# Rescheduling of the attention phase: new places for projection, normalisation and router tasks, K projected before V, and a reworked prologue

A Trainium2 kernel in raw Bass, reviewed for correctness before it was run.

## The reference

~~~python
import numpy as np
import jax
import jax.numpy as jnp
def _softmax(x, axis=-1):
    return jax.nn.softmax(x, axis=axis)
def _gelu(x):
    return jax.nn.gelu(x, approximate=True)
def _silu(x):
    return jax.nn.silu(x)
def _sigmoid(x):
    return jax.nn.sigmoid(x)
def _layernorm(x, axis=-1, eps=1e-05):
    m = jnp.mean(x, axis=axis, keepdims=True)
    v = jnp.var(x, axis=axis, keepdims=True)
    return (x - m) / jnp.sqrt(v + eps)
def _scatter_add(tgt, idx, src, axis=0):
    return tgt.at[idx].add(src)
def _segment_sum(src, seg, n):
    return jax.ops.segment_sum(src, seg, n)
kernel_name = 'mk_seq_preln_d1_jaxref_r4_6d8ef3'
def setup_inputs(seed: int=0):
    np.random.seed(seed)
    _w = jnp.asarray
    def _L0_attn_setup():
        import jax, jax.numpy as jnp
        import numpy as np
        D_MODEL = 512
        N_QUERY = 4
        N_HEAD = 8
        D_HEAD = D_MODEL // (N_QUERY * N_HEAD)
        D_KV = D_HEAD * N_HEAD
        BATCH, SEQ = (2, 512)
        key = jax.random.key(seed)
        ks = jax.random.split(key, 5)
        w_scale = 1.0 / np.sqrt(D_MODEL).astype(np.float32)
        x = jax.random.normal(ks[0], (BATCH, SEQ, D_MODEL), jnp.float32)
        Wq = jax.random.normal(ks[1], (D_MODEL, D_MODEL), jnp.float32) * w_scale
        Wk = jax.random.normal(ks[2], (D_KV, D_MODEL), jnp.float32) * w_scale
        Wv = jax.random.normal(ks[3], (D_KV, D_MODEL), jnp.float32) * w_scale
        memory = jax.random.normal(ks[4], (D_KV, D_KV), jnp.float32) * 0.02
        memory_norm = jnp.ones((D_KV, 1), jnp.float32)
        memory_weight = jnp.ones((1,), jnp.float32)
        return dict(x=x, Wq=Wq, Wk=Wk, Wv=Wv, memory=memory, memory_norm=memory_norm, memory_weight=memory_weight)
    _L0_attn_in = _L0_attn_setup()
    def _L0_ffn_setup():
        import jax, jax.numpy as jnp
        import numpy as np
        TOP_K = 4
        ROUTED_SCALE = 1.0
        NORM_TOPK = True
        B, S, H = (1, 512, 512)
        E, I = (16, 192)
        IS = 192
        key = jax.random.key(seed)
        ks = jax.random.split(key, 8)
        s = 0.02
        return {'hidden_states': jax.random.normal(ks[0], (B, S, H), jnp.float32), 'router_w': jax.random.normal(ks[1], (E, H), jnp.float32) * s, 'e_bias': jax.random.normal(ks[2], (E,), jnp.float32) * s, 'gate_up_proj': jax.random.normal(ks[3], (E, 2 * I, H), jnp.float32) * s, 'down_proj': jax.random.normal(ks[4], (E, H, I), jnp.float32) * s, 'shared_gate_w': jax.random.normal(ks[5], (IS, H), jnp.float32) * s, 'shared_up_w': jax.random.normal(ks[6], (IS, H), jnp.float32) * s, 'shared_down_w': jax.random.normal(ks[7], (H, IS), jnp.float32) * s}
    _L0_ffn_in = _L0_ffn_setup()
    _d = {'L0_attn_x': _L0_attn_in['x'], 'L0_attn_Wq': _L0_attn_in['Wq'], 'L0_attn_Wk': _L0_attn_in['Wk'], 'L0_attn_Wv': _L0_attn_in['Wv'], 'L0_attn_memory': _L0_attn_in['memory'], 'L0_attn_memory_norm': _L0_attn_in['memory_norm'], 'L0_attn_memory_weight': _L0_attn_in['memory_weight'], 'L0_ffn_router_w': _L0_ffn_in['router_w'], 'L0_ffn_e_bias': _L0_ffn_in['e_bias'], 'L0_ffn_gate_up_proj': _L0_ffn_in['gate_up_proj'], 'L0_ffn_down_proj': _L0_ffn_in['down_proj'], 'L0_ffn_shared_gate_w': _L0_ffn_in['shared_gate_w'], 'L0_ffn_shared_up_w': _L0_ffn_in['shared_up_w'], 'L0_ffn_shared_down_w': _L0_ffn_in['shared_down_w']}
    _x0 = _d['L0_attn_x']
    _d['L0_attn_x'] = jax.random.normal(jax.random.fold_in(jax.random.key(seed), 1), (8, 512, 512), dtype=_x0.dtype)
    del _x0
    return _d
def reference(L0_attn_x, L0_attn_Wq, L0_attn_Wk, L0_attn_Wv, L0_attn_memory, L0_attn_memory_norm, L0_attn_memory_weight, L0_ffn_router_w, L0_ffn_e_bias, L0_ffn_gate_up_proj, L0_ffn_down_proj, L0_ffn_shared_gate_w, L0_ffn_shared_up_w, L0_ffn_shared_down_w):
    def _L0_attn_ref(x, Wq, Wk, Wv, memory, memory_norm, memory_weight):
        import jax, jax.numpy as jnp
        import numpy as np
        D_MODEL = 512
        N_QUERY = 4
        N_HEAD = 8
        D_HEAD = D_MODEL // (N_QUERY * N_HEAD)
        D_KV = D_HEAD * N_HEAD
        BATCH, SEQ = (2, 512)
        b, s, d = x.shape
        q = x @ Wq.T
        k = x @ Wk.T
        v = x @ Wv.T
        qh = q.reshape(b, s, N_QUERY, N_HEAD, D_HEAD)
        kh = k.reshape(b, s, N_HEAD, D_HEAD)
        vh = v.reshape(b, s, N_HEAD, D_HEAD)
        scale = np.float32(1.0 / np.sqrt(np.float32(D_HEAD)))
        scores = jnp.einsum('bsqhd,bthd->bqhst', qh, kh) * scale
        probs = jax.nn.softmax(scores, axis=-1)
        a_dot = jnp.einsum('bqhst,bthd->bsqhd', probs, vh)
        a_dot = a_dot.reshape(b, s, N_QUERY * N_HEAD, D_HEAD)
        sigma_q = jax.nn.elu(q.reshape(b, s, N_QUERY, D_KV))
        a_mem = sigma_q @ memory / (sigma_q @ memory_norm)
        a_mem = a_mem.reshape(b, s, N_QUERY * N_HEAD, D_HEAD)
        w = jax.nn.sigmoid(memory_weight)
        out = a_dot * (1.0 - w) + a_mem * w
        return out.reshape(b, s, D_MODEL)
    def _L0_ffn_ref(hidden_states, router_w, e_bias, gate_up_proj, down_proj, shared_gate_w, shared_up_w, shared_down_w):
        import jax, jax.numpy as jnp
        import numpy as np
        TOP_K = 4
        ROUTED_SCALE = 1.0
        NORM_TOPK = True
        B, S, H = (1, 512, 512)
        E, I = (16, 192)
        IS = 192
        orig_shape = hidden_states.shape
        x = hidden_states.reshape(-1, orig_shape[-1])
        T = x.shape[0]
        scores = jax.nn.sigmoid(x @ router_w.T)
        _, topk_idx = jax.lax.top_k(scores + e_bias[None, :], TOP_K)
        topk_w = jnp.take_along_axis(scores, topk_idx, axis=1)
        if NORM_TOPK:
            topk_w = topk_w / (topk_w.sum(axis=-1, keepdims=True) + 1e-20)
        topk_w = topk_w * ROUTED_SCALE
        combine = jnp.zeros((T, E), x.dtype).at[jnp.arange(T)[:, None], topk_idx].add(topk_w)
        def step(acc, xs):
            gu_w, d_w, c = xs
            gu = x @ gu_w.T
            g, u = jnp.split(gu, 2, axis=1)
            y = jax.nn.silu(g) * u @ d_w.T
            return (acc + c[:, None] * y, None)
        routed, _ = jax.lax.scan(step, jnp.zeros_like(x), (gate_up_proj, down_proj, combine.T))
        shared = jax.nn.silu(x @ shared_gate_w.T) * (x @ shared_up_w.T) @ shared_down_w.T
        return (routed + shared).reshape(orig_shape)
    x = L0_attn_x
    x = x + _L0_attn_ref(_layernorm(x, axis=-1), L0_attn_Wq, L0_attn_Wk, L0_attn_Wv, L0_attn_memory, L0_attn_memory_norm, L0_attn_memory_weight)
    x = x + _L0_ffn_ref(_layernorm(x, axis=-1), L0_ffn_router_w, L0_ffn_e_bias, L0_ffn_gate_up_proj, L0_ffn_down_proj, L0_ffn_shared_gate_w, L0_ffn_shared_up_w, L0_ffn_shared_down_w)
    return x
_drawn_inputs = setup_inputs
def setup_inputs(seed=0):
    import zlib
    import numpy as np
    out = dict(_drawn_inputs(seed))
    spreads = {'L0_attn_memory_norm': (1.0, 0.2)}
    factors = {'L0_ffn_router_w': 4.583,
     'L0_ffn_e_bias': 8.0,
     'L0_ffn_gate_up_proj': 3.954,
     'L0_ffn_down_proj': 3.957,
     'L0_ffn_shared_gate_w': 3.002,
     'L0_ffn_shared_up_w': 2.937,
     'L0_ffn_shared_down_w': 2.939}
    for name, (base, spread) in spreads.items():
        noise = np.random.default_rng([zlib.crc32(name.encode()), seed]).standard_normal(out[name].shape)
        drawn = base * np.exp(spread * noise) if base else spread * noise
        out[name] = jnp.asarray(drawn.astype(out[name].dtype))
    for name, factor in factors.items():
        out[name] = (out[name] * factor).astype(out[name].dtype)
    return out
~~~

## The kernel before

This version passed the check below.

Parts that the change does not touch are left out, as marked.

~~~python
from contextlib import ExitStack
import numpy as np
import concourse.bass as bass
from concourse import mybir
ALU = mybir.AluOpType
ACT = mybir.ActivationFunctionType
F32 = mybir.dt.float32
BF16 = mybir.dt.bfloat16
U32 = mybir.dt.uint32
I32 = mybir.dt.int32
AX_X = mybir.AxisListType.X
P = 128
D = 512
DC = D // P
SEQ = 512
NQ = 4
NH = 8
DH = 16
UT = 256
EPS = 1e-5
E = 16
K = 4
I = 192
IR = I - P
EARLY = 16
PARTS = 3
RW = 529
CW = D
TOK = D + E
ROWS = 6 * DH
MROWS = 2
MEM = 3
SCALE = 1.0 / float(np.sqrt(np.float32(DH)))
# ... lines 34 to 36 left out
def attention(nc, T, io, shared, keep, scratch):
    x, wq, wk, wv, memory, memory_norm, memory_weight, router_w, e_bias = io
    NU = T // UT
    ctx = ExitStack()
    def sb(name, shape, dt=F32):
        return ctx.enter_context(nc.sbuf_tensor(name, shape, dt))
    def sem(name):
        return ctx.enter_context(nc.semaphore(name))
# ... lines 45 to 96 left out
    ps_max = ctx.enter_context(nc.psum_tensor("ps_max", [P, 2, 2, SEQ], F32))
    ps_exp = ctx.enter_context(nc.psum_tensor("ps_exp", [P, 2, SEQ], F32))
    ps_pv = ctx.enter_context(nc.psum_tensor("ps_pv", [P, SEQ], F32))
    ps_misc = ctx.enter_context(nc.psum_tensor("ps_misc", [P, SEQ], F32))
# ... lines 101 to 174 left out
    QK_DMAS = NH * 16
    STAGED = 9 * 16
    ROUTER = 13
    SLOTS = 6
    NB = NU
    PHASES = [(0, None, None, 2), (2, 0, None, 1), (3, 1, None, 2), (5, 3, 0, 1), (6, 4, 1, NU - 7), (NU - 1, NB - 3, NU - 6, 1),
              (None, NB - 2, NU - 5, 1), (None, NB - 1, NU - 4, 1), (None, NB, NU - 3, 1), (None, None, NU - 2, 2)]
    def phases(eng, body, first, last):
        for a0, b0, c0, repeats in PHASES:
            if b0 is None:
                first() if c0 is None else last()
            elif repeats == 1:
                body(a0, b0, c0)
            else:
                with eng.Fori(0, repeats) as r:
                    body(*(None if i is None else r + i for i in (a0, b0, c0)))
    def heads_of(b):
        return [(k, 4 * b + k) for k in range(4)]
    PLACES = 32
    APART_A, APART_C = 26, 10
    MEM_ROUNDS = [[(0, 0), (0, 1), (0, 2)], [(0, 3), (1, 0), (1, 1)], [(1, 2), (1, 3)]]
    def schedule(of_a, of_next, of_c):
        def at(place):
            for table, p in ((of_a, place), (of_next, place - PLACES), (of_c, place)):
                for task in table.get(p, []):
                    task()
        return at
    def next_of(a):
        return None if a is None or (isinstance(a, int) and a == NU - 1) else a + 1
    def ends(tables, apart):
        for p in range(-PLACES, PLACES + apart * (len(tables) - 1)):
            for n, table in enumerate(tables):
                for task in table.get(p - apart * n, []):
                    task()
    def early(table):
        return {p: tasks for p, tasks in table.items() if p < 0}
    def prologue(of_a):
        ends([of_a(0), of_a(1), early(of_a(2))], APART_A)
    def epilogue(of_c):
        ends([of_c(NU - 2), of_c(NU - 1)], APART_C)
    def xn2_of(c):
        return keep["last_rows"] if isinstance(c, int) and c == NU - 1 else xn2
    def runs(g, lo, hi):
        return lo <= g < hi if isinstance(g, int) else True
    NG = 4 * NB
    block = ctx.enter_context(nc.Block())
    @block.sync
    def _(sp):
        def wait(s, n):
            sp.wait_ge(s, n)
            sp.sem_inc(s_spg, 1)
        def store_xm(a):
            wait(s_am, MEM * a + MEM)
            sp.dma_start(XM[bass.ds(a, 1)].rearrange("o t p d -> (o p) t d"), am[:]).then_inc(s_xmst, 16)
        def load_x(a):
            rows = x.rearrange("(u t p) d -> p u t d", p=P, t=2)
            sp.dma_start(x_sb[:, bass.ds(a % 2, 1)], rows[:, bass.ds(a, 1), :, :]).then_inc(s_x, 16)
        def stage_head(b, k, g):
# ... lines 233 to 241 left out
            for to, part in enumerate((0, 0, 0, 1, 1, 2)):
                sp.dma_start(ks[to * DH:(to + 1) * DH, k], kk[part * DH:(part + 1) * DH]).then_inc(s_stage[k], 16)
        def loads(a, b, c):
            if c is not None:
# ... lines 246 to 254 left out
        def next_x(a):
            if next_of(a) is not None:
                if not (isinstance(a, int) and a == 0):
                    wait(s_am, MEM * a)
                load_x(a + 1)
        def store_x2(c):
            wait(s_x2, 2 * c + 2)
            sp.dma_start(X2[bass.ds(c, 1)].rearrange("o t p d -> (o p) t d"), x2[:]).then_inc(s_x2st, 16)
        def store_xn2(c):
            wait(s_xn2, 2 * c + 2)
            sp.dma_start(XN2[bass.ds(c, 1)].rearrange("o t p d -> (o p) t d"), xn2_of(c)[:, :, 0:D]).then_inc(s_x2st, 16)
        def body(a, b, c):
            for k, g in heads_of(b):
                if runs(g, 0, NG):
                    stage_head(b, k, g)
                if k == 0:
                    loads(a, b, c)
                if k == 1:
                    next_x(a)
                if k == 2 and c is not None:
                    store_x2(c)
                    store_xn2(c)
        def first():
            next_x(0)
            next_x(1)
            store_xm(0)
        def last():
# ... lines 282 to 290 left out
        sp.dma_start(gate[:, 0:1], memory_weight.partition_broadcast(P)).then_inc(s_const, 16)
        sp.dma_start(w_sb[:, :, 0:D], wq).then_inc(s_w, 16)
        sp.dma_start(w_sb[:, :, D:D + P], wk).then_inc(s_w, 16)
        sp.dma_start(w_sb[:, :, D + P:], wv).then_inc(s_w, 16)
        sp.dma_start(mem_sb[:, 0:P], memory).then_inc(s_w, 16)
        sp.dma_start(mem_sb[:, P:P + 1], memory_norm).then_inc(s_w, 16)
        sp.dma_start(rw_sb[:], router_w).then_inc(s_eb, 16)
        sp.dma_start(eb_sb[:], e_bias.partition_broadcast(P)).then_inc(s_eb, 16)
# ... lines 299 to 302 left out
        sp.wait_ge(s_ws, 48)
        sp.wait_ge(s_x2st, 32 * NU)
    @block.gpsimd
    def _(pool):
# ... lines 307 to 317 left out
        def clear_sums():
            wait(s_zero, 1)
            wait(s_w, 16 * 5)
            late = SUM[1][EARLY * P:T].rearrange("(t p) d -> p t d", p=P)
            pool.dma_start(late, zero[:, 0:D].unsqueeze(1).to_broadcast([P, T // P - EARLY, D])).then_inc(s_clear, 16)
            for to in range(2):
                pool.dma_start(SUM[to][T:T + P], zero[:, 0:D]).then_inc(s_clear, 16)
        def rstd(u, mv_, rs_, ready, steps, done):
            wait(ready, 2 * u + 2)
            var = mv_[:, :, 1]
# ... lines 328 to 338 left out
        def split(a, chunk):
            wait(s_qf, 3 * a + 2 + chunk)
            if chunk == 0 and not (isinstance(a, int) and a == 0):
                wait(s_qk, QK_DMAS * a)
            of = slice(2, NQ + 1) if chunk == 0 else slice(0, 2)
            copy(parts[:, of, 0], qf[:, of]).then_inc(s_split, 1)
            wait(s_split, 6 * a + 3 * chunk + 1)
            pool.tensor_tensor(rest[:, of], qf[:, of], parts[:, of, 0], ALU.subtract).then_inc(s_split, 1)
            wait(s_split, 6 * a + 3 * chunk + 2)
            copy(parts[:, of, 1], rest[:, of]).then_inc(s_split, 1)
            wait(s_split, 6 * a + 3 * chunk + 3)
            pool.tensor_tensor(parts[:, of, 2], rest[:, of], parts[:, of, 1], ALU.subtract).then_inc(s_parts, 1)
        def store_split(a):
            wait(s_parts, 2 * a + 2)
            for h in range(NH):
                dst = QK[bass.ds(2 * (a // 2) + h // 4, 1), h % 4].rearrange("o q (s d) t -> (o d) (q s) t", d=DH)
                pool.dma_start(dst[:, :, bass.ds((a % 2) * UT, UT)],
                               parts[h * DH:(h + 1) * DH].rearrange("p q s t -> p (q s) t")).then_inc(s_qk, 16)
        def elu(a):
            wait(s_eq, a + 1)
            pool.tensor_scalar(sg[:], sg[:], 1.0, -1.0, ALU.min, ALU.add).then_inc(s_eq1, 1)
# ... lines 360 to 366 left out
        def scatter(c):
            wait(s_slot, c + 1)
            wait(s_xn2, 2 * c + 2)
            for t in range(2):
                for j in range(K):
                    at = slot_now[:, t, j:j + 1]
                    pool.indirect_dma_start(XS, bass.IndirectOffsetOnAxis(ap=at, axis=0), xn2_of(c)[:, t],
                                             None).then_inc(s_sct, 16)
        def of_a(a):
            if a is None:
                return {}
            return {-10: [lambda: rstd(a, mv, rs, s_mv, s_rst, s_rstd)],
                    10: [lambda: split(a, 0)], 16: [lambda: split(a, 1), lambda: elu(a), lambda: store_split(a)]}
        def of_c(c):
            if c is None:
                return {}
            of = {10: [lambda: rstd(c, mv2, rs2, s_mv2, s_rst2, s_rstd2)]}
            if not (isinstance(c, int) and c == NU - 1):
                of[31] = [lambda: scatter(c)]
            return of
        def body(a, b, c):
            at = schedule(of_a(a), of_a(next_of(a)), of_c(c))
            for k, g in heads_of(b):
                for p in range(8):
                    if p == 1 and runs(g, 0, NG):
                        stage_v(b, k, g)
                    at(8 * k + p)
        clear_sums()
        phases(pool, body, lambda: prologue(of_a), lambda: epilogue(of_c))
        pool.wait_ge(s_sct, (NU - 1) * 2 * K * 16)
        pool.wait_ge(s_clear, 16 * 3)
    @block.scalar
    def _(act):
        act.wait_ge(s_const, 16 * 5)
        act.activation(gate[:, 1:2], gate[:, 0:1], ACT.Exp, scale=-1.0).then_inc(s_gate, 1)
        def of_a(a):
            if a is None:
                return {}
            def xnT_out(t):
                act.wait_ge(s_xnTp, 2 * a + t + 1)
                act.activation(xnT[:, :, t * P:(t + 1) * P], ps_misc[:, :].rearrange("p (c t) -> p c t", c=DC),
                               ACT.Copy).then_inc(s_xnT, 1)
            def v_out():
                act.wait_ge(s_proj, 4 * a + 1)
                act.activation(v_all[:, bass.ds(2 * a, 2)], ps_misc[:, 0:UT].rearrange("p (t f) -> p t f", t=2),
                               ACT.Copy, scale=gate[:, 3:4]).then_inc(s_v, 1)
            def q_out(j):
                act.wait_ge(s_proj, 4 * a + (4, 2)[j])
                if j == 1 and not (isinstance(a, int) and a == 0):
                    act.wait_ge(s_parts, 2 * a)
                    act.wait_ge(s_sig, a)
                act.activation(qf[:, 2 * j:2 * j + 2], ps_misc[:, :].rearrange("p (q t) -> p q t", q=2),
                               ACT.Copy).then_inc(s_qf, 1)
            def k_out():
                act.wait_ge(s_proj, 4 * a + 3)
                act.activation(qf[:, NQ], ps_misc[:, 0:UT], ACT.Copy).then_inc(s_qf, 1)
            def exp_q():
                act.wait_ge(s_qf, 3 * a + 3)
                act.activation(sg[:], qf[:, 0:NQ], ACT.Exp).then_inc(s_eq, 1)
            return {-4: [lambda: xnT_out(0)], -2: [lambda: xnT_out(1)], 1: [v_out], 7: [lambda: q_out(1)], 9: [k_out],
                    15: [lambda: q_out(0)], 16: [exp_q]}
        def of_c(c):
            if c is None:
                return {}
            def xn2T_out(t):
                act.wait_ge(s_xn2Tp, 2 * c + t + 1)
                act.activation(xn2T[:, :, t * P:(t + 1) * P], ps_misc[:, :].rearrange("p (c t) -> p c t", c=DC),
                               ACT.Copy).then_inc(s_xn2T, 1)
            def exp_logits():
                act.wait_ge(s_lg, c + 1)
                act.activation(rt[:, 0], ps_misc[:, 0:2 * E].rearrange("p (t e) -> p t e", t=2), ACT.Exp,
                               scale=-1.0).then_inc(s_el, 1)
            return {16: [lambda: xn2T_out(0)], 20: [lambda: xn2T_out(1)], 25: [exp_logits]}
        def body(a, b, c):
            at = schedule(of_a(a), of_a(next_of(a)), of_c(c))
            def exps(g, s, qs_):
                for q in qs_:
                    n = 16 * g + 4 * s + q - 32
                    act.wait_ge(s_sc, n + 1)
                    if q == 0 and not (isinstance(g, int) and g < 3):
                        act.wait_ge(s_pv, 4 * g + s - 11)
                    act.activation(prob[:, s, q], ps_exp[:, q % 2], ACT.Exp, scale=SCALE).then_inc(s_exp, 1)
# ... lines 449 to 459 left out
            def max_rows(g, k):
                act.wait_ge(s_mT, g)
                for part in range(MROWS):
                    act.dma_start(qs[ROWS + part:ROWS + part + 1, (k + 3) % 4].rearrange("p q (s j) -> p (q s) j", j=P),
                                  mT[16 * part:16 * part + 16, (k + 1) % 2]).then_inc(s_mrow[(k + 3) % 4], 16)
            for k, g in heads_of(b):
                for s in range(4):
                    for half_ in range(2):
                        p = 2 * s + half_
                        if runs(g, 2, NG + 2):
                            exps(g, s, (2 * half_, 2 * half_ + 1))
                        if p == 0 and runs(g, 3, NG + 3):
                            oT_out(g)
                        if p == 4 and runs(g, 1, NG + 1):
                            max_rows(g, k)
                        at(8 * k + p)
                        if p == 3 and runs(g, 1, NG + 1):
                            mT_out(g, k)
        phases(act, body, lambda: prologue(of_a), lambda: epilogue(of_c))
    @block.vector
    def _(dve):
        dve.memset(ones[:], 1.0).then_inc(s_cst, 1)
        dve.memset(ks[ROWS:ROWS + 32, :, :], 1.0).then_inc(s_cst, 1)
        dve.memset(cnt[:], 0.0).then_inc(s_cst, 1)
        dve.wait_ge(s_gate, 1)
        dve.tensor_scalar(gate[:, 2:3], gate[:, 1:2], 1.0, None, ALU.add).then_inc(s_gate, 1)
# ... lines 486 to 499 left out
        dve.sem_inc(s_misc, 1)
        dve.wait_ge(s_w, 16 * 5)
        dve.tensor_scalar(mem_sb[:, 0:P], mem_sb[:, 0:P], gate[:, 1:2], None, ALU.mult).then_inc(s_memw, 1)
        def gated(s, n):
# ... lines 504 to 509 left out
        def of_a(a):
            if a is None:
                return {}
            def x_of(t):
                return x_sb[:, bass.ds(a % 2, 1), t].rearrange("p o d -> p (o d)")
            def a_stats(t):
                gated(s_x, 16 * a + 16)
                stats_of(a, t, x_of(t), stats, mv, s_bn, s_mv)
            def a_norm(t):
                dve.wait_ge(s_rstd, a + 1)
                if not (isinstance(a, int) and a == 0):
                    dve.wait_ge(s_xnTp, 2 * a)
                dve.tensor_scalar(xn[:, t], x_of(t), mv[:, t, 0:1], rs[:, 3, t:t + 1], ALU.subtract, ALU.mult).then_inc(s_xn, 1)
            def elu():
                dve.wait_ge(s_eq1, a + 1)
                if not (isinstance(a, int) and a == 0):
                    dve.wait_ge(s_amp, MEM * a)
                dve.tensor_tensor(sig[:], qf[:, 0:NQ], sg[:], ALU.max).then_inc(s_sig, 1)
            def mem_out(n):
                pieces = MEM_ROUNDS[n]
                dve.wait_ge(s_amp, MEM * a + n + 1)
                sums_ = ps_misc[:, 0:len(pieces) * (P + 1)].rearrange("p (i f) -> p i f", f=P + 1)
                dve.reciprocal(rn[:, n % 2, 0:len(pieces)].unsqueeze(2), sums_[:, :, P:P + 1]).then_inc(s_rn, 1)
                dve.wait_ge(s_rn, MEM * a + n + 1)
                if n == 0 and not (isinstance(a, int) and a == 0):
                    dve.wait_ge(s_xmst, 16 * a)
                for i, (t, q) in enumerate(pieces):
                    f = slice(q * P, (q + 1) * P)
                    last = dve.scalar_tensor_tensor(am[:, t, f], sums_[:, i, 0:P], rn[:, n % 2, i:i + 1], x_of(t)[:, f],
                                                    ALU.mult, ALU.add)
                last.then_inc(s_am, 1)
            return {-16: [lambda: a_stats(0)], -14: [lambda: a_stats(1)], -7: [lambda: a_norm(0)], -6: [lambda: a_norm(1)], 20: [elu], 21: [lambda: mem_out(0)], 23: [lambda: mem_out(1)],
                    31: [lambda: mem_out(2)]}
        def of_c(c):
            if c is None:
                return {}
            def c_residual(t):
                dve.wait_ge(s_xml, 16 * c + 16)
                dve.wait_ge(s_o, 8 * (c // 2) + 8)
                if not (isinstance(c, int) and c == 0):
                    dve.wait_ge(s_x2st, 32 * c)
                for hf in range(2):
# ... lines 552 to 556 left out
                last.then_inc(s_x2, 1)
            def c_stats(t):
                gated(s_x2, 2 * c + t + 1)
                stats_of(c, t, x2[:, t], stats2, mv2, s_bn2, s_mv2)
            def c_norm(t):
                if not (isinstance(c, int) and c in (0, NU - 1)):
                    dve.wait_ge(s_sct, 2 * K * 16 * c)
                    dve.wait_ge(s_xn2Tp, 2 * c)
                dve.wait_ge(s_rstd2, c + 1)
                dve.tensor_scalar(xn2_of(c)[:, t, 0:D], x2[:, t], mv2[:, t, 0:1], rs2[:, 3, t:t + 1], ALU.subtract,
                                  ALU.mult).then_inc(s_xn2, 1)
            def link(ins, n):
                ins.then_inc(s_rt, 1)
                gated(s_rt, ROUTER * c + n)
            def router():
                if isinstance(c, int) and c == 0:
                    dve.wait_ge(s_eb, 48)
# ... lines 574 to 576 left out
                link(dve.tensor_tensor(rt[:, 2], rt[:, 1], eb_sb[:, :].unsqueeze(1).to_broadcast([P, 2, E]), ALU.add), 3)
            def best():
                for t in range(2):
                    link(dve.max(top8[:, t], rt[:, 2, t]), 4 + t)
                for t in range(2):
                    link(dve.max_index(idx8[:, t], top8[:, t], rt[:, 2, t]), 6 + t)
            def chosen():
                link(dve.tensor_copy(idxf[:], idx8[:, :, 0:K]), 8)
                link(dve.tensor_tensor(mk[:], iota16[:, 0:E].unsqueeze(1).unsqueeze(1).to_broadcast([P, 2, K, E]),
                                       idxf[:, :, :].unsqueeze(3).to_broadcast([P, 2, K, E]), ALU.is_equal), 9)
                dve.tensor_reduce(mkb[:], mk[:, :, :, :].rearrange("p t k e -> p t e k"), AX_X, ALU.max).then_inc(s_mkb, 1)
            def weights():
                link(dve.tensor_tensor(rt[:, 2], mkb[:], rt[:, 1], ALU.mult), 10)
                link(dve.tensor_reduce(wk4[:, 0, :, 0:1], rt[:, 2], AX_X, ALU.add), 11)
# ... lines 591 to 593 left out
            def link2(ins, n):
                ins.then_inc(s_rt2, 1)
                dve.wait_ge(s_rt2, SLOTS * c + n)
            def ranks_of():
                dve.wait_ge(s_rkp, c + 1)
                ranks = ps_misc[:, 0:3 * E].rearrange("p (t e) -> p t e", e=E)
                link2(dve.tensor_tensor(rk[:, 0], ranks[:, 0:2], cnt[:, 0].unsqueeze(1).to_broadcast([P, 2, E]), ALU.add), 1)
                dve.tensor_tensor(cnt[:, 0], ranks[:, 2], cnt[:, 0], ALU.add).then_inc(s_misc, 1)
            def slots():
                link2(dve.reciprocal(wk4[:, 2, :, 0:1], wk4[:, 1, :, 0:1]), 2)
                link2(dve.tensor_tensor(xn2_of(c)[:, :, CW:CW + E], rt[:, 2], wk4[:, 2, :, 0:1].to_broadcast([P, 2, E]),
                                        ALU.mult), 3)
                link2(dve.tensor_tensor(rk[:, 1], rk[:, 0], ebase[:, :].unsqueeze(1).to_broadcast([P, 2, E]), ALU.add), 4)
                link2(dve.tensor_tensor(mw[:], mk[:], rk[:, 1].unsqueeze(2).to_broadcast([P, 2, K, E]), ALU.mult), 5)
                link2(dve.tensor_reduce(slotf[:], mw[:], AX_X, ALU.add), 6)
                last = isinstance(c, int) and c == NU - 1
                if not (last or isinstance(c, int) and c == 0):
                    dve.wait_ge(s_sct, 2 * K * 16 * c)
                dve.tensor_scalar(xn2_of(c)[:, :, TOK:TOK + 1].bitcast(U32), tokf[:, :].unsqueeze(2), -float(UT), None, ALU.add)
                dve.tensor_copy((keep["last_slots"] if last else slot_now)[:], slotf[:]).then_inc(s_slot, 1)
            return {6: [lambda: c_residual(0)], 7: [lambda: c_residual(1)], 8: [lambda: c_stats(0)], 9: [lambda: c_stats(1)],
                    13: [lambda: c_norm(0)], 14: [lambda: c_norm(1)], 26: [router], 27: [best], 28: [chosen],
                    29: [ranks_of], 30: [weights], 31: [slots]}
        def body(a, b, c):
            at = schedule(of_a(a), of_a(next_of(a)), of_c(c))
            def split_max(g, k):
                dve.wait_ge(s_maxd, 8 * g)
                j = (k + 1) % 2
                if not (isinstance(g, int) and g < 3):
                    dve.wait_ge(s_mTp, g - 2)
                dve.tensor_scalar(mb[:, j, 0], mx[:, j], -1.0, None, ALU.mult).then_inc(s_mh, 1)
                dve.wait_ge(s_mh, g)
# ... lines 626 to 638 left out
                                  rec[:, :].unsqueeze(2).to_broadcast([P, 16, DH]), ALU.mult).then_inc(s_o, 1)
            for k, g in heads_of(b):
                for s in range(4):
                    for half_ in range(2):
                        p = 2 * s + half_
                        if p == 0 and runs(g, 1, NG + 1):
                            split_max(g, k)
                        if runs(g, 0, NG):
                            maxima(g, k, s, half_)
                        if p == 2 and runs(g, 3, NG + 3):
                            o_out(g, k)
                        at(8 * k + p)
        phases(dve, body, lambda: prologue(of_a), lambda: epilogue(of_c))
    @block.tensor
    def _(pe):
        pe.wait_ge(s_const, 16 * 5)
        pe.wait_ge(s_cst, 5)
        last_use = []
        def free_misc():
            for s, n in last_use:
                pe.wait_ge(s, n)
        def set_free(s, n):
            last_use[:] = [(s, n)]
        def transposes(src, t, ready, n, done):
            pe.wait_ge(ready, n)
            for i in range(DC):
                mm = pe.transpose(ps_misc[:, i * P:(i + 1) * P], src[:, t, i * P:(i + 1) * P], identf[:])
            mm.then_inc(done, 1)
        def of_a(a):
            if a is None:
                return {}
            def a_T(t):
                free_misc()
                transposes(xn, t, s_xn, 2 * a + t + 1, s_xnTp)
                set_free(s_xnT, 2 * a + t + 1)
            def a_v():
                free_misc()
                if isinstance(a, int) and a == 0:
                    pe.wait_ge(s_w, 16 * 5)
                pe.wait_ge(s_xnT, 2 * a + 2)
                for t in range(2):
                    for i in range(DC):
                        mm = pe.matmul(ps_misc[:, t * P:(t + 1) * P], xnT[:, i, t * P:(t + 1) * P],
                                       w_sb[:, i, D + P:D + 2 * P], start=(i == 0), stop=(i == DC - 1))
                mm.then_inc(s_proj, 1)
                set_free(s_v, a + 1)
            def a_q(j, part):
                steps = [(q, i) for q in range(2) for i in range(DC)]
                if part == 0:
                    free_misc()
                for q, i in steps[(0, 3, 6)[part]:(3, 6, 8)[part]]:
                    o = (2 * j + q) * P
                    mm = pe.matmul(ps_misc[:, q * UT:(q + 1) * UT], w_sb[:, i, o:o + P], xnT[:, i], start=(i == 0),
                                   stop=(i == DC - 1))
                if part == 2:
                    mm.then_inc(s_proj, 1)
                    set_free(s_qf, 3 * a + (3, 1)[j])
            def a_k():
                free_misc()
                for i in range(DC):
                    mm = pe.matmul(ps_misc[:, 0:UT], w_sb[:, i, D:D + P], xnT[:, i], start=(i == 0), stop=(i == DC - 1))
                mm.then_inc(s_proj, 1)
                set_free(s_qf, 3 * a + 2)
            def a_mem(n):
                free_misc()
                if isinstance(a, int) and a == 0 and n == 0:
                    pe.wait_ge(s_memw, 1)
                pe.wait_ge(s_sig, a + 1)
                for i, (t, q) in enumerate(MEM_ROUNDS[n]):
                    mm = pe.matmul(ps_misc[:, i * (P + 1):(i + 1) * (P + 1)], sig[:, q, t * P:(t + 1) * P], mem_sb[:],
                                   start=True, stop=True)
                mm.then_inc(s_amp, 1)
                set_free(s_am, MEM * a + n + 1)
            return {-4: [lambda: a_T(0)], -2: [lambda: a_T(1)], 1: [a_v], 5: [lambda: a_q(1, 0)], 6: [lambda: a_q(1, 1)],
                    7: [lambda: a_q(1, 2)], 9: [a_k], 13: [lambda: a_q(0, 0)], 14: [lambda: a_q(0, 1)], 15: [lambda: a_q(0, 2)],
                    21: [lambda: a_mem(0)], 23: [lambda: a_mem(1)], 31: [lambda: a_mem(2)]}
        def of_c(c):
            if c is None:
                return {}
            def c_T(t):
                free_misc()
                transposes(xn2_of(c), t, s_xn2, 2 * c + t + 1, s_xn2Tp)
                set_free(s_xn2T, 2 * c + t + 1)
            def c_logits():
                if isinstance(c, int) and c == 0:
                    pe.wait_ge(s_eb, 48)
                free_misc()
                pe.wait_ge(s_xn2T, 2 * c + 2)
                for t in range(2):
                    for i in range(DC):
                        mm = pe.matmul(ps_misc[:, t * E:(t + 1) * E], xn2T[:, i, t * P:(t + 1) * P], rw_sb[:, i],
                                       start=(i == 0), stop=(i == DC - 1))
                mm.then_inc(s_lg, 1)
                set_free(s_el, c + 1)
            def c_rank():
                free_misc()
                pe.wait_ge(s_mkb, c + 1)
                for to, terms in enumerate((((before, 0),), ((before, 1), (ones, 0)), ((ones, 0), (ones, 1)))):
                    for n, (m, t) in enumerate(terms):
                        mm = pe.matmul(ps_misc[:, to * E:(to + 1) * E], m[:], mkb[:, t], start=(n == 0),
                                       stop=(n == len(terms) - 1))
                mm.then_inc(s_rkp, 1)
                set_free(s_misc, c + 2)
            return {16: [lambda: c_T(0)], 20: [lambda: c_T(1)], 25: [c_logits], 29: [c_rank]}
        def body(a, b, c):
            last_use[:] = ([(s_xnT, 2 * a + 2)] if a is not None else [(s_am, MEM * NU)]) + (
                [(s_am, MEM * a)] if a is not None else []) + ([(s_misc, c + 1)] if c is not None else [])
            at = schedule(of_a(a), of_a(next_of(a)), of_c(c))
            def scores_for_max(g, k, s, p):
                if not (isinstance(g, int) and 8 * g + 2 * s + p < 2):
                    pe.wait_ge(s_maxd, 8 * g + 2 * s + p - 1)
                if s == 0 and p == 0:
                    pe.wait_ge(s_stage[k], STAGED * (b + 1))
                for i in range(2):
                    st = 2 * p + i
                    mm = pe.matmul(ps_max[:, p, i], qs[0:ROWS, k, s, st * P:(st + 1) * P], ks[0:ROWS, k], start=True,
                                   stop=True)
                mm.then_inc(s_maxp, 1)
            def scores(g, k, s, qs_):
                kk = (k + 2) % 4
# ... lines 759 to 767 left out
            def pv(g, kk, t, n):
# ... lines 769 to 773 left out
                for q in range(NQ):
                    mm = pe.matmul(ps_pv[32 * q:32 * q + 32, :], vs[:, kk, t], prob[:, t, q], start=(t == 0), stop=(t == 3))
                mm.then_inc(s_pv, 1)
            def max_T(g, k):
                free_misc()
                pe.wait_ge(s_mb, g)
                pe.transpose(misc_b[0:32, 0:P], mb[:, (k + 1) % 2].rearrange("p a n -> p (a n)"), identb[:]).then_inc(s_mTp, 1)
                set_free(s_mT, g)
            def o_T(g):
                free_misc()
                pe.wait_ge(s_oT, g - 2)
                for i in range(4):
                    mm = pe.transpose(ps_misc[:, i * P:(i + 1) * P], oT[:, i * P:(i + 1) * P], identf[:])
                mm.then_inc(s_otp, 1)
                set_free(s_o, g - 2)
            for k, g in heads_of(b):
                for s in range(4):
                    for half_ in range(2):
# ... lines 792 to 796 left out
                        if runs(g, 2, NG + 2):
                            scores(g, k, s, (2 * half_ + 1,))
                        if p == 0 and runs(g, 3, NG + 3):
                            for t in (2, 3):
                                pv(g - 1, (k + 1) % 4, t, 4 * g - 12 + t)
                        if p == 4 and runs(g, 2, NG + 2):
                            for t in (0, 1):
                                pv(g, (k + 2) % 4, t, 4 * g - 8 + t)
                        at(8 * k + p)
                        if p == 2 and runs(g, 3, NG + 3):
                            o_T(g)
                        if p == 3 and runs(g, 1, NG + 1):
                            max_T(g, k)
        def last():
            last_use[:] = [(s_misc, NU - 1)]
            epilogue(of_c)
        phases(pe, body, lambda: prologue(of_a), last)
    ctx.close()
def feed_forward(nc, T, io, keep, scratch, out):
    wts_w, dnr_w = io
    NT = T // P
    NR = NT * K + E
    LATE = NT - EARLY
# ... lines 820 to 822 left out
    W = DC * 2 * I + D
    POOL_PADS = 10
    PIECES = [[(0, slice(0, I))], [(2 * P, slice(0, P)), (I, slice(P, I))]]
    ORDER = [t0 + 2 * n for n in range(LATE // 2) for t0 in (EARLY, 0)]
    ZERO_ROW = sizes(T)[1]
    ctx = ExitStack()
    def sb(name, shape, dt=F32):
        return ctx.enter_context(nc.sbuf_tensor(name, shape, dt))
    def sem(name):
        return ctx.enter_context(nc.semaphore(name))
# ... lines 833 to 859 left out
    ps_x = ctx.enter_context(nc.psum_tensor("ps_x", [P, 2, DC, P], F32))
    ps_gu = ctx.enter_context(nc.psum_tensor("ps_gu", [P, 2, D], F32))
    ps_h = ctx.enter_context(nc.psum_tensor("ps_h", [P, DC, P], F32))
    ps_y = ctx.enter_context(nc.psum_tensor("ps_y", [P, 2, D], F32))
# ... lines 864 to 895 left out
    SHARED, ROUTED = 0, 1
# ... lines 897 to 1086 left out
    def _(dve):
# ... lines 1088 to 1112 left out
        def onehots():
            step(dve.tensor_tensor(onehot[:], jt[:, 1].unsqueeze(2).to_broadcast(bc), iota16[:, :].unsqueeze(1).to_broadcast(bc),
                                   ALU.is_equal))
            step(dve.tensor_tensor(big, onehot[:], small[:, 6].unsqueeze(1).to_broadcast(bc), ALU.mult))
        def tables():
            step(dve.tensor_reduce(jt[:, 3], big, AX_X, ALU.add))
            step(dve.tensor_tensor(jt[:, 3], jt[:, 3], jrow[:, 1], ALU.add))
# ... lines 1120 to 1124 left out
        def hT_out(pair):
            dve.wait_ge(s_hp, pair.h + 1)
            after(dve.wait_ge, s_yp, pair.h)
            dve.tensor_copy(hT[:], ps_h[:, 0:3]).then_inc(s_hT, 1)
        def weights(pair):
            for i in range(2):
                dve.wait_ge(s_x[pair.slot(i)], 16 * pair.q + 16)
# ... lines 1132 to 1190 left out
    def _(pe):
        def transpose_x(pair):
            for i in range(2):
# ... lines 1194 to 1196 left out
                for d in range(DC):
                    mm = pe.transpose(ps_x[:, i, d], xt[:, slot, d * P:(d + 1) * P], identf[:])
                mm.then_inc(s_xp, 1)
        def experts(pair):
            if not pair.exists or pair.kind == SHARED:
                return [None, None]
            return [pe.value_load(tab[0:1, 1, bass.ds(j, 1)], min_val=0, max_val=E - 1) for j in pair.j]
        def of_expert(e, part):
            return wts_sb[:, bass.ds(e, 1), part].rearrange("p o n -> p (o n)")
        def gate_up(pair, i, e):
# ... lines 1207 to 1210 left out
            for d in range(DC):
                w = sgu_sb[:, d] if pair.kind == SHARED else of_expert(e, slice(2 * I * d, 2 * I * (d + 1)))
                mm = pe.matmul(ps_gu[:, i, 0:2 * I], xT[:, i, d], w, start=(d == 0), stop=(d == DC - 1))
            mm.then_inc(s_gu, 1)
        def transpose_h(pair):
            pe.wait_ge(s_h, 2 * pair.h + 2)
# ... lines 1217 to 1220 left out
        def down(pair, es):
# ... lines 1222 to 1228 left out
            for i in range(2):
                half = slice(i * IR, (i + 1) * IR)
                w = sdnr_sb[half] if pair.kind == SHARED else dnr_sb[half, pair.par]
                mm = pe.matmul(ps_y[:, i], hT[half, 2], w, start=False, stop=True)
            mm.then_inc(s_yp, 1)
        def body(before, pair, following, later):
            if is_at(pair, H0):
# ... lines 1236 to 1251 left out
INPUTS = ["wq", "wk", "wv", "memory", "memory_norm", "memory_weight", "router_w", "e_bias"]
def build(nc, T, a, out):
    zero_row = sizes(T)[1]
    NU = T // UT
    def dram(name, shape, dt=F32):
        return nc.dram_tensor(name, shape, dt).ap()
# ... lines 1258 to 1271 left out
def constants(T):
# ... lines 1273 to 1277 left out
    return {
        "c_identf": np.eye(P, dtype=np.float32),
        "c_before": (i[:, None] < i[None, :]).astype(np.float32),
        "c_iota16": np.tile(np.arange(E, dtype=np.float32), (P, 1)),
        "c_iotap": i[:, None].astype(np.float32),
        "c_ebase": np.tile(np.arange(E, dtype=np.float32) * stride, (P, 1)),
        "c_jrow": np.tile(jrow.astype(np.float32), (P, 1, 1)),
    }
def kept(nc, ctx, T):
    def sb(name, shape, dt=F32):
        return ctx.enter_context(nc.sbuf_tensor(name, shape, dt))
# ... lines 1289 to 1292 left out
def kernel(L0_attn_x, L0_attn_Wq, L0_attn_Wk, L0_attn_Wv, L0_attn_memory, L0_attn_memory_norm, L0_attn_memory_weight,
# ... lines 1294 to 1301 left out
    B, S, _ = x.shape
    T = B * S
# ... lines 1304 to 1325 left out
    a = {k: nc.dram_tensor(f"in_{k}", v.shape, mybir.dt.from_np(v.dtype), kind="ExternalInput").ap() for k, v in arrays.items()}
    out = nc.dram_tensor("out", [B, S, D], F32, kind="ExternalOutput").ap()
# ... lines 1328 to 1331 left out
~~~

## The change

The change tightens the software pipeline of the attention phase. K is projected first, split across the body boundary, so that the bf16 splitting on GpSimd can start sooner. The normalisation and router steps of the second half move to earlier places, and the row-max transposes now precede the output transposes. The prologue becomes a list of table parts, each with its own shift, so that unit 1's projections run ahead of unit 0's memory rounds.

~~~diff
--- before.py
+++ after.py
@@ -190,9 +190,9 @@
                     body(*(None if i is None else r + i for i in (a0, b0, c0)))
     def heads_of(b):
         return [(k, 4 * b + k) for k in range(4)]
     PLACES = 32
-    APART_A, APART_C = 26, 10
+    APART_C = 10
     MEM_ROUNDS = [[(0, 0), (0, 1), (0, 2)], [(0, 3), (1, 0), (1, 1)], [(1, 2), (1, 3)]]
     def schedule(of_a, of_next, of_c):
         def at(place):
             for table, p in ((of_a, place), (of_next, place - PLACES), (of_c, place)):
@@ -200,19 +200,20 @@
                     task()
         return at
     def next_of(a):
         return None if a is None or (isinstance(a, int) and a == NU - 1) else a + 1
-    def ends(tables, apart):
-        for p in range(-PLACES, PLACES + apart * (len(tables) - 1)):
-            for n, table in enumerate(tables):
-                for task in table.get(p - apart * n, []):
+    def ends(tables):
+        for p in range(-PLACES, 3 * PLACES):
+            for table, by in tables:
+                for task in table.get(p - by, []):
                     task()
-    def early(table):
-        return {p: tasks for p, tasks in table.items() if p < 0}
+    def part(table, lo, hi):
+        return {p: tasks for p, tasks in table.items() if lo <= p < hi}
     def prologue(of_a):
-        ends([of_a(0), of_a(1), early(of_a(2))], APART_A)
+        ends([(part(of_a(0), -PLACES, 21), 0), (part(of_a(1), -PLACES, 20), 22), (part(of_a(0), 21, PLACES), 17),
+              (part(of_a(1), 20, PLACES), 30), (part(of_a(2), -PLACES, 0), 70)])
     def epilogue(of_c):
-        ends([of_c(NU - 2), of_c(NU - 1)], APART_C)
+        ends([(of_c(NU - 2), 0), (of_c(NU - 1), APART_C)])
     def xn2_of(c):
         return keep["last_rows"] if isinstance(c, int) and c == NU - 1 else xn2
     def runs(g, lo, hi):
         return lo <= g < hi if isinstance(g, int) else True
@@ -268,9 +269,8 @@
                 if runs(g, 0, NG):
                     stage_head(b, k, g)
                 if k == 0:
                     loads(a, b, c)
-                if k == 1:
                     next_x(a)
                 if k == 2 and c is not None:
                     store_x2(c)
                     store_xn2(c)
@@ -379,9 +379,9 @@
                     10: [lambda: split(a, 0)], 16: [lambda: split(a, 1), lambda: elu(a), lambda: store_split(a)]}
         def of_c(c):
             if c is None:
                 return {}
-            of = {10: [lambda: rstd(c, mv2, rs2, s_mv2, s_rst2, s_rstd2)]}
+            of = {8: [lambda: rstd(c, mv2, rs2, s_mv2, s_rst2, s_rstd2)]}
             if not (isinstance(c, int) and c == NU - 1):
                 of[31] = [lambda: scatter(c)]
             return of
         def body(a, b, c):
@@ -406,26 +406,27 @@
                 act.wait_ge(s_xnTp, 2 * a + t + 1)
                 act.activation(xnT[:, :, t * P:(t + 1) * P], ps_misc[:, :].rearrange("p (c t) -> p c t", c=DC),
                                ACT.Copy).then_inc(s_xnT, 1)
             def v_out():
-                act.wait_ge(s_proj, 4 * a + 1)
+                act.wait_ge(s_proj, 4 * a + 3)
                 act.activation(v_all[:, bass.ds(2 * a, 2)], ps_misc[:, 0:UT].rearrange("p (t f) -> p t f", t=2),
                                ACT.Copy, scale=gate[:, 3:4]).then_inc(s_v, 1)
             def q_out(j):
                 act.wait_ge(s_proj, 4 * a + (4, 2)[j])
                 if j == 1 and not (isinstance(a, int) and a == 0):
-                    act.wait_ge(s_parts, 2 * a)
                     act.wait_ge(s_sig, a)
                 act.activation(qf[:, 2 * j:2 * j + 2], ps_misc[:, :].rearrange("p (q t) -> p q t", q=2),
                                ACT.Copy).then_inc(s_qf, 1)
             def k_out():
-                act.wait_ge(s_proj, 4 * a + 3)
+                act.wait_ge(s_proj, 4 * a + 1)
+                if not (isinstance(a, int) and a == 0):
+                    act.wait_ge(s_parts, 2 * a)
                 act.activation(qf[:, NQ], ps_misc[:, 0:UT], ACT.Copy).then_inc(s_qf, 1)
             def exp_q():
                 act.wait_ge(s_qf, 3 * a + 3)
                 act.activation(sg[:], qf[:, 0:NQ], ACT.Exp).then_inc(s_eq, 1)
-            return {-4: [lambda: xnT_out(0)], -2: [lambda: xnT_out(1)], 1: [v_out], 7: [lambda: q_out(1)], 9: [k_out],
-                    15: [lambda: q_out(0)], 16: [exp_q]}
+            return {-4: [lambda: xnT_out(0)], -2: [lambda: xnT_out(1)], 1: [k_out], 7: [lambda: q_out(1)], 9: [v_out],
+                    15: [lambda: q_out(0)], 17: [exp_q]}
         def of_c(c):
             if c is None:
                 return {}
             def xn2T_out(t):
@@ -435,9 +436,9 @@
             def exp_logits():
                 act.wait_ge(s_lg, c + 1)
                 act.activation(rt[:, 0], ps_misc[:, 0:2 * E].rearrange("p (t e) -> p t e", t=2), ACT.Exp,
                                scale=-1.0).then_inc(s_el, 1)
-            return {16: [lambda: xn2T_out(0)], 20: [lambda: xn2T_out(1)], 25: [exp_logits]}
+            return {12: [lambda: xn2T_out(0)], 16: [lambda: xn2T_out(1)], 17: [exp_logits]}
         def body(a, b, c):
             at = schedule(of_a(a), of_a(next_of(a)), of_c(c))
             def exps(g, s, qs_):
                 for q in qs_:
@@ -469,12 +470,12 @@
                         if runs(g, 2, NG + 2):
                             exps(g, s, (2 * half_, 2 * half_ + 1))
                         if p == 0 and runs(g, 3, NG + 3):
                             oT_out(g)
-                        if p == 4 and runs(g, 1, NG + 1):
+                        if p == 3 and runs(g, 1, NG + 1):
                             max_rows(g, k)
                         at(8 * k + p)
-                        if p == 3 and runs(g, 1, NG + 1):
+                        if p == 2 and runs(g, 1, NG + 1):
                             mT_out(g, k)
         phases(act, body, lambda: prologue(of_a), lambda: epilogue(of_c))
     @block.vector
     def _(dve):
@@ -537,10 +538,10 @@
                     f = slice(q * P, (q + 1) * P)
                     last = dve.scalar_tensor_tensor(am[:, t, f], sums_[:, i, 0:P], rn[:, n % 2, i:i + 1], x_of(t)[:, f],
                                                     ALU.mult, ALU.add)
                 last.then_inc(s_am, 1)
-            return {-16: [lambda: a_stats(0)], -14: [lambda: a_stats(1)], -7: [lambda: a_norm(0)], -6: [lambda: a_norm(1)], 20: [elu], 21: [lambda: mem_out(0)], 23: [lambda: mem_out(1)],
-                    31: [lambda: mem_out(2)]}
+            return {-19: [lambda: a_stats(0)], -18: [lambda: a_stats(1)], -7: [lambda: a_norm(0)], -6: [lambda: a_norm(1)],
+                    20: [elu], 21: [lambda: mem_out(0)], 23: [lambda: mem_out(1)], 29: [lambda: mem_out(2)]}
         def of_c(c):
             if c is None:
                 return {}
             def c_residual(t):
@@ -610,11 +611,11 @@
                 if not (last or isinstance(c, int) and c == 0):
                     dve.wait_ge(s_sct, 2 * K * 16 * c)
                 dve.tensor_scalar(xn2_of(c)[:, :, TOK:TOK + 1].bitcast(U32), tokf[:, :].unsqueeze(2), -float(UT), None, ALU.add)
                 dve.tensor_copy((keep["last_slots"] if last else slot_now)[:], slotf[:]).then_inc(s_slot, 1)
-            return {6: [lambda: c_residual(0)], 7: [lambda: c_residual(1)], 8: [lambda: c_stats(0)], 9: [lambda: c_stats(1)],
-                    13: [lambda: c_norm(0)], 14: [lambda: c_norm(1)], 26: [router], 27: [best], 28: [chosen],
-                    29: [ranks_of], 30: [weights], 31: [slots]}
+            return {4: [lambda: c_residual(0)], 5: [lambda: c_residual(1)], 6: [lambda: c_stats(0)], 7: [lambda: c_stats(1)],
+                    10: [lambda: c_norm(0)], 11: [lambda: c_norm(1)], 18: [router], 19: [best], 22: [chosen],
+                    25: [ranks_of], 28: [weights], 30: [slots]}
         def body(a, b, c):
             at = schedule(of_a(a), of_a(next_of(a)), of_c(c))
             def split_max(g, k):
                 dve.wait_ge(s_maxd, 8 * g)
@@ -644,9 +645,9 @@
                         if p == 0 and runs(g, 1, NG + 1):
                             split_max(g, k)
                         if runs(g, 0, NG):
                             maxima(g, k, s, half_)
-                        if p == 2 and runs(g, 3, NG + 3):
+                        if p == 3 and runs(g, 3, NG + 3):
                             o_out(g, k)
                         at(8 * k + p)
         phases(dve, body, lambda: prologue(of_a), lambda: epilogue(of_c))
     @block.tensor
@@ -672,11 +673,8 @@
                 transposes(xn, t, s_xn, 2 * a + t + 1, s_xnTp)
                 set_free(s_xnT, 2 * a + t + 1)
             def a_v():
                 free_misc()
-                if isinstance(a, int) and a == 0:
-                    pe.wait_ge(s_w, 16 * 5)
-                pe.wait_ge(s_xnT, 2 * a + 2)
                 for t in range(2):
                     for i in range(DC):
                         mm = pe.matmul(ps_misc[:, t * P:(t + 1) * P], xnT[:, i, t * P:(t + 1) * P],
                                        w_sb[:, i, D + P:D + 2 * P], start=(i == 0), stop=(i == DC - 1))
@@ -691,15 +689,20 @@
                     mm = pe.matmul(ps_misc[:, q * UT:(q + 1) * UT], w_sb[:, i, o:o + P], xnT[:, i], start=(i == 0),
                                    stop=(i == DC - 1))
                 if part == 2:
                     mm.then_inc(s_proj, 1)
-                    set_free(s_qf, 3 * a + (3, 1)[j])
-            def a_k():
-                free_misc()
-                for i in range(DC):
+                    set_free(s_qf, 3 * a + (3, 2)[j])
+            def a_k(part):
+                if part == 0:
+                    free_misc()
+                    if isinstance(a, int) and a == 0:
+                        pe.wait_ge(s_w, 16 * 5)
+                    pe.wait_ge(s_xnT, 2 * a + 2)
+                for i in (0, 1) if part == 0 else (2, 3):
                     mm = pe.matmul(ps_misc[:, 0:UT], w_sb[:, i, D:D + P], xnT[:, i], start=(i == 0), stop=(i == DC - 1))
-                mm.then_inc(s_proj, 1)
-                set_free(s_qf, 3 * a + 2)
+                if part == 1:
+                    mm.then_inc(s_proj, 1)
+                    set_free(s_qf, 3 * a + 1)
             def a_mem(n):
                 free_misc()
                 if isinstance(a, int) and a == 0 and n == 0:
                     pe.wait_ge(s_memw, 1)
@@ -708,11 +711,12 @@
                     mm = pe.matmul(ps_misc[:, i * (P + 1):(i + 1) * (P + 1)], sig[:, q, t * P:(t + 1) * P], mem_sb[:],
                                    start=True, stop=True)
                 mm.then_inc(s_amp, 1)
                 set_free(s_am, MEM * a + n + 1)
-            return {-4: [lambda: a_T(0)], -2: [lambda: a_T(1)], 1: [a_v], 5: [lambda: a_q(1, 0)], 6: [lambda: a_q(1, 1)],
-                    7: [lambda: a_q(1, 2)], 9: [a_k], 13: [lambda: a_q(0, 0)], 14: [lambda: a_q(0, 1)], 15: [lambda: a_q(0, 2)],
-                    21: [lambda: a_mem(0)], 23: [lambda: a_mem(1)], 31: [lambda: a_mem(2)]}
+            return {-4: [lambda: a_T(0)], -2: [lambda: a_T(1)], -1: [lambda: a_k(0)], 1: [lambda: a_k(1)],
+                    5: [lambda: a_q(1, 0)], 6: [lambda: a_q(1, 1)], 7: [lambda: a_q(1, 2)], 9: [a_v],
+                    13: [lambda: a_q(0, 0)], 14: [lambda: a_q(0, 1)], 15: [lambda: a_q(0, 2)],
+                    21: [lambda: a_mem(0)], 23: [lambda: a_mem(1)], 29: [lambda: a_mem(2)]}
         def of_c(c):
             if c is None:
                 return {}
             def c_T(t):
@@ -738,12 +742,12 @@
                         mm = pe.matmul(ps_misc[:, to * E:(to + 1) * E], m[:], mkb[:, t], start=(n == 0),
                                        stop=(n == len(terms) - 1))
                 mm.then_inc(s_rkp, 1)
                 set_free(s_misc, c + 2)
-            return {16: [lambda: c_T(0)], 20: [lambda: c_T(1)], 25: [c_logits], 29: [c_rank]}
+            return {12: [lambda: c_T(0)], 16: [lambda: c_T(1)], 17: [c_logits], 25: [c_rank]}
         def body(a, b, c):
-            last_use[:] = ([(s_xnT, 2 * a + 2)] if a is not None else [(s_am, MEM * NU)]) + (
-                [(s_am, MEM * a)] if a is not None else []) + ([(s_misc, c + 1)] if c is not None else [])
+            last_use[:] = ([(s_xnT, 2 * a + 2)] if a is not None else []) + [(s_am, MEM * (NU if a is None else a))] + (
+                [(s_misc, c + 1)] if c is not None else [])
             at = schedule(of_a(a), of_a(next_of(a)), of_c(c))
             def scores_for_max(g, k, s, p):
                 if not (isinstance(g, int) and 8 * g + 2 * s + p < 2):
                     pe.wait_ge(s_maxd, 8 * g + 2 * s + p - 1)
@@ -802,12 +806,12 @@
                         if p == 4 and runs(g, 2, NG + 2):
                             for t in (0, 1):
                                 pv(g, (k + 2) % 4, t, 4 * g - 8 + t)
                         at(8 * k + p)
-                        if p == 2 and runs(g, 3, NG + 3):
+                        if p == 2 and runs(g, 1, NG + 1):
+                            max_T(g, k)
+                        if p == 3 and runs(g, 3, NG + 3):
                             o_T(g)
-                        if p == 3 and runs(g, 1, NG + 1):
-                            max_T(g, k)
         def last():
             last_use[:] = [(s_misc, NU - 1)]
             epilogue(of_c)
         phases(pe, body, lambda: prologue(of_a), last)
~~~

## The check

The check is the build for the chip, then a run in the instruction-level simulator with its race detector on. The run must end, and the outputs must be finite and agree with the reference within bounds. The ways it can end:

A. it passes
B. a data race: two accesses to the same memory (SBUF, PSUM or DRAM) that nothing orders, a PSUM bank conflict among them
C. a semaphore race: a wait that different increments can meet, or an increment or clear that is not ordered with a wait and can change what the wait sees
D. deadlock or hang: instructions wait on each other for ever, whether the build finds the cycle, the simulator stops, or the run times out
E. NaN or inf turns up in an output or on the way
F. wrong values: finite, but they differ from the reference by more than the check allows
G. a read of memory that was never written or still holds another tile's data, or an access out of bounds
H. the build refuses the kernel: no space, an operand or instruction that the hardware rules do not allow, or a check of the builder such as low-precision accumulation
I. the chip stops the program with an error

## The review, before the run

**K/V swap.** PE now emits K, q(1), V, q(0), so `s_proj` reaches 4a+1 to 4a+4 in that order. The waits in `k_out` (+1), `q_out` (+2, +4) and `v_out` (+3) match.
- `s_qf` counts K, q(1), q(0). `split` chunk 0 needs 3a+2 and reads planes 2 to 4, so K and q(1) are both present.
- The `s_parts` wait moved to `k_out`, which precedes `q_out(1)` on ACT, so `qf` is protected.
- `exp_q` overwrites `sg` only after the `s_sig` wait in `q_out(1)`.

**`a_k` split over places 31 and 1.** Nothing touches `ps_misc` at places 0 and 1. `max_T` runs at p==2 and `o_T` at p==3, so the open accumulation group survives. The `last_use` reset at body start is replaced by `set_free(s_qf, 3a+1)` before the next `free_misc`.

**Bodies with a None.** `c_rank` moved from 29 to 25, so `o_T` at 27 is now the last user of `ps_misc`, and the reset list drops `s_o`. The next user is `max_T`, which waits for `s_mb`. DVE raises that in `split_max`, after `o_out`. This is ordered.

**Prologue.** On PE: unit 0 projections (-4 to 15), unit 1 (18 to 37), unit 0 memory (38, 40, 46), unit 1 memory (51, 53, 59), unit 2 early (66 to 69).
- `elu(1)` at 50 waits `s_amp` ≥ 3, reached at 46.
- `mem_out(1,0)` needs `store_xm(0)`, which needs `s_am` = 3, reached at 46.
- No cycle found.

**Steady body.** From place 12 on, PE, ACT and DVE agree on the order of `ps_misc` users: 12, 13–15, 16, 17, 18, 19, 21, 23, 25, 26, 27, 28, 29, 30, 31. The earlier `next_x` still waits `s_am` ≥ 3a. `rstd` at 8 precedes `c_norm` at 10.

**Epilogue: the place that deserves the least trust.** `APART_C` stays 10, while the router chain was stretched from places 26–31 to 18–30. Before, unit NU-1's router ran at 36, after unit NU-2's `slots` at 31. T is 4096 and NU is 16, so the two units are 14 and 15. DVE now issues:
- 18 `router`(14), 19 `best`(14), 20 and 21 `c_norm`(15), 22 `chosen`(14), 25 `ranks_of`(14)
- 28 `weights`(14), then 28 `router`(15), because 18+10 = 28
- 29 `best`(15), then 30 `slots`(14)

`weights`(14) leaves the masked scores in `rt[:, 2]` with `tensor_tensor(rt[:, 2], mkb[:], rt[:, 1], ALU.mult)`. `router`(15) then executes `tensor_tensor(rt[:, 2], rt[:, 1], eb_sb..., ALU.add)` into the same storage, since `rt` has no index by unit. `slots`(14) afterwards reads `rt[:, 2]` to form `xn2_of(c)[:, :, CW:CW + E]`. It therefore stores unit 15's unmasked score plus bias, divided by unit 14's sum.

Nothing stops this order:
- `router`(15) needs `s_el` = 16. That follows logits(15) at PE 27, which needs only `c_norm`(15) at 21 and `ranks_of`(14) at 25.
- `s_rt` reaches 13·14+13 in `weights`(14), so the links of `router`(15) count correctly.
- `slots` uses `s_rt2`, in order.
- All accesses are on DVE and separated by `link` waits, so there is no race to report and no hang.

`scatter(14)` carries the bad combine weights into XS. All 256 tokens of unit 14, about 6% of the output rows, get wrong routed weights. Logits have a standard deviation near 2, so the sigmoids vary widely between tokens. The routed term is close to the residual in size, so the error is tenths to units, finite and far above rounding.

The other shared buffers survive the overlap: `mk` is rewritten at 32, `rk` at 35, `wk4` at 38. In loop bodies the whole chain of one c ends at place 30, before the next c starts.

A 2%, B 4%, C 1%, D 4%, E 1%, F 86%, G 1%, H 1%, I 0%.

Forecast: F

## The result

The version gave wrong values.

~~~text
output 0 (8, 512, 512): relative error 8.570e-02 (under 2e-2 is asked for); farthest at (7, 231, 413): -3.2916595935821533 for 0.9503494501113892
~~~

## The repair

A later version passed the same check. Against the failing version:

~~~diff
--- before.py
+++ after.py
@@ -185,19 +185,19 @@
                 first() if c0 is None else last()
             elif repeats == 1:
                 body(a0, b0, c0)
             else:
                 with eng.Fori(0, repeats) as r:
                     body(*(None if i is None else r + i for i in (a0, b0, c0)))
     def heads_of(b):
         return [(k, 4 * b + k) for k in range(4)]
     PLACES = 32
-    APART_C = 10
+    APART_C = 13
     MEM_ROUNDS = [[(0, 0), (0, 1), (0, 2)], [(0, 3), (1, 0), (1, 1)], [(1, 2), (1, 3)]]
     def schedule(of_a, of_next, of_c):
         def at(place):
             for table, p in ((of_a, place), (of_next, place - PLACES), (of_c, place)):
                 for task in table.get(p, []):
                     task()
         return at
     def next_of(a):
         return None if a is None or (isinstance(a, int) and a == NU - 1) else a + 1
~~~

## Why

The fault lies in the epilogue, where the second-half tasks of the last two units are interleaved:

- `ends([(of_c(NU - 2), 0), (of_c(NU - 1), APART_C)])`, with `APART_C = 10`
- the new place table for the vector engine: `18: [router], 19: [best], 22: [chosen], 25: [ranks_of], 28: [weights], 30: [slots]`

T is 8 × 512 = 4096 and UT is 256, so NU is 16 and the two units are 14 and 15. The router tables have no index by unit. `rt[:, 2]` is one piece of storage that both units use.

In the old table the chain ran from place 26 to place 31. At a shift of 10, `router` of unit 15 came at 36, after `slots` of unit 14 at 31. The change stretched the chain to places 18 to 30 and left the shift at 10. `ends` now issues these tasks on the vector engine:

1. Place 28: `weights` of unit 14 runs `tensor_tensor(rt[:, 2], mkb[:], rt[:, 1], ALU.mult)`. This leaves the masked scores in `rt[:, 2]`.
2. Place 28, second table (18 + 10): `router` of unit 15 overwrites `rt[:, 2]` with its own scores plus `eb_sb`.
3. Place 30: `slots` of unit 14 multiplies `rt[:, 2]` by `wk4[:, 2, :, 0:1]` into `xn2_of(c)[:, :, CW:CW + E]`.

The rows of unit 14 therefore carry unit 15's unmasked, biased scores, scaled by unit 14's reciprocal. `scatter` writes those rows to `XS`. The values are finite and only the combine weights are wrong. The slots come from `mk` and `rk`, which unit 15 rewrites only at places 32 and 35.

No checker objects earlier. All three accesses are on one engine, with `link` waits between them. They are well ordered, but in the wrong order.

The message agrees. The farthest element, (7, 231, 413), is flat token 7 × 512 + 231 = 3815. Unit 14 covers tokens 3584 to 3839. If the relative error is a ratio of norms, 8.570e-02 with 256 of 4096 rows affected would mean about 0.34 within those rows.

The repair is one line, `APART_C = 13`. `router` of unit 15 now falls at 31, after `slots` of unit 14 at 30. This removes the overlap, so it cures the fault and does not merely silence the check. Every other line of the change stands in the version that passed: K before V, the new prologue, the other new places. The stretched router table stands too, so none of these lines fails once the shift is 13.

A shift of 12 should also hold, because both tasks would fall at place 30 and the table of unit 14 comes first. That was not run. Eleven would not hold, since `router` would fall at 29.

The evidence does not show the error row by row, so that unit 14 alone is wrong follows from the code and from one element. The size of the error was not derived either, because the feed-forward lines that use the weights are left out.

## On a chip

Yes, it would do the same harm on a chip: the wrong order is in the vector engine's own instruction stream, and unit 14's tokens would get wrong combine weights with no error raised. This rests on the code, and on the Trainium skill's page "PSUM — Partial Sum Buffer", which says that the VectorE queue is strict FIFO. The kernel was not run on a chip here.

## The review in hindsight

The review named the fault and the letter. The deciding step was to lay the new places of units 14 and 15 on one line with the unchanged shift, "28 `weights`(14), then 28 `router`(15), because 18+10 = 28", and then to ask which buffer lives from 28 to 30 without an index by unit. It also checked that no semaphore held `router` of unit 15 back, which ruled out a hang at that task. The failing element lies in unit 14, as it predicted.

One claim had nothing worked out behind it: "The routed term is close to the residual in size". No magnitude was computed, and the forecast did not need it beyond being far above the bound.

## What to carry to other kernels

When tasks move within a hand-placed pipeline, recompute every fixed spacing that overlaps two units. For each buffer without an index by unit, the spacing must not put a write of the next unit between a write of this unit and the last read of that value, and at equal places on one engine the issue order decides. Between engines, check the semaphores as well. Look at prologues and epilogues separately from the steady loop, because they may overlap units where the loop body does not. A race detector does not help when one engine performs both accesses, with waits between them, in a fixed but wrong order; only the comparison with the reference showed it here.
